# Modulated transformer block: latent causal attention and gated feed-forward with packed weights

A Trainium2 kernel in raw Bass, and a series of changes to it. Each change is traced through the code, then its result is given.

The kernel runs 1024 tokens as two halves of four 128-row tiles through modulated layer norm, latent attention and a gated feed-forward whose packed weights VectorE decodes group by group. TensorE writes the eight PSUM banks, with half 0's attention in banks 0 to 3 and half 1's in banks 4 to 7, where modulation products also live for a time. ScalarE evaluates exponentials and GELU and makes most high parts of split operands, while VectorE and GpSimd compute the low parts, statistics and residuals. Each engine has its own instruction stream, and counting semaphores such as `s_done`, `s_max` and `p_hi` order every exchange of a buffer or bank. The two halves are interleaved, so half 1's projections are issued among half 0's attention steps.

## The inputs

The reference program's inputs, by name, type and shape:

~~~text
L0_attn_x: float32 [1, 1024, 256]
L0_attn_W_to_kv: float32 [64, 256]
L0_attn_W_compress: float32 [32, 64]
L0_attn_ln_gamma: float32 [32]
L0_attn_ln_beta: float32 [32]
L0_attn_W_q_comp: float32 [32, 32]
L0_attn_W_kv_comp: float32 [64, 32]
L0_attn_W_comp2lat: float32 [64, 32]
L0_attn_W_out_res: float32 [256, 64]
L0_attn_b_out_res: float32 [256]
L0_ffn_gate_W_packed: int32 [2048, 128]
L0_ffn_gate_scales: float32 [2048, 8]
L0_ffn_up_W_packed: int32 [2048, 128]
L0_ffn_up_scales: float32 [2048, 8]
L0_ffn_down_W_packed: int32 [256, 1024]
L0_ffn_down_scales: float32 [256, 64]
L0_c: float32 [1, 256]
L0_wmod: float32 [256, 1536]
~~~

## The kernel

This version passes the check below. Parts that the changes do not touch are left out, as marked.

~~~python
from contextlib import ExitStack
import numpy as np
import concourse.bass as bass
from concourse import mybir
from concourse.alu_op_type import AluOpType as ALU
ACT = mybir.ActivationFunctionType
AX_X = mybir.AxisListType.X
F32 = mybir.dt.float32
F32R = mybir.dt.float32r
F16 = mybir.dt.float16
BF16 = mybir.dt.bfloat16
I32 = mybir.dt.int32
P = 128
T, D = 1024, 256
DLAT, DC = 64, 32
FF = 2048
TILES = T // P
HALF = 512
HT = HALF // P
KT = D // P
GROUPS = FF // (2 * P)
UNITS = 2 * GROUPS
WORDS = 3 * 2 * P
BLOCK = 32
REP = BLOCK // 2
EPS = 1e-5
SCALE = float(1.0 / np.sqrt(np.float32(DC)))
RSQRT_SEED = float(0x5F3759DF)
FP16_BIAS = 2.0 ** 14
C_ID, C_SELQ, C_SELK, C_MASK, C_MASKT, C_QM = 0, P, 2 * P, 3 * P, 4 * P, 5 * P
C_KM, C_OM, C_WM, C_N = C_QM + 1, C_QM + 2, C_QM + 3, C_QM + 4
A_KV, A_OUT, A_LAT, A_CMP, A_N = 0, D, 2 * D, 2 * D + 4 * DC, 2 * D + 5 * DC
QK = 3 * DC
OW = D + 2
B_QK, B_V, B_GAMMA, B_BETA, B_N = 0, 4 * DC, 5 * DC, 5 * DC + 1, 5 * DC + 2
SA, CA, GA, SB, CB, GB = range(6)
M_SA, M_CA, M_SB, M_CB, M_N = 0, 2, 4, 6, 8
RING = 3
N_LN1, N_LNC, N_LN2 = 0, 2, 4
DECODE_STEPS = 7
EARLY = 2
POOL_UNITS = 2 * (GROUPS - 1)
STEPS_AT_START = 11
H0_BLOCK = 5
H1_UNIT = 12
def build_block(nc, x, wmod, c_col, attn64, attn32, b_out, consts, rope, packed, scales, out):
    with ExitStack() as ctx:
        def sb(name, shape, dt=F32):
            return ctx.enter_context(nc.sbuf_tensor(name, shape, dt))
        def sem(name):
            return ctx.enter_context(nc.semaphore(name))
        ps = ctx.enter_context(nc.psum_tensor("ps", [P, 8, 512], F32))
        MODA_B, GA_B, WC_B, WO_B = 4, 5, 6, 7
        GATE, UP, Y = 0, 1, 2
        xres = sb("xres", [P, TILES, D])
        wmod_sb = sb("wmod_sb", [P, KT, 6 * D])
        c_sb = sb("c_sb", [P, KT])
        a64 = sb("a64", [DLAT, A_N])
# ... lines 59 to 66 left out
        silu_t = sb("silu_t", [P, 3, KT])
        silu = sb("silu", [P, KT])
        mods = sb("mods", [P, M_N])
        ga_t = sb("ga_t", [P, 2, D])
        ga_b = sb("ga_b", [P, D])
        gab = sb("gab", [P, D])
        gb_b = sb("gb_b", [P, D])
        wsum = sb("wsum", [DLAT, D])
        wo = sb("wo", [P, D])
        wo_hi = sb("wo_hi", [P, D], F32R)
        WOS = sb("WOS", [P, OW], F32R)
# ... lines 78 to 94 left out
        QS = sb("QS", [P, 2, HALF], F32R)
        KS = sb("KS", [P, T], F32R)
        VS = sb("VS", [P, TILES, 2, P], F32R)
# ... lines 98 to 100 left out
        PF = sb("PF", [P, RING, HALF])
        PH = sb("PH", [P, RING, HALF], F32R)
        PL = sb("PL", [P, RING, HALF], F32R)
        o_hi = sb("o_hi", [P, HALF], F32R)
        OS = sb("OS", [P, HALF], F32R)
        H = sb("H", [P, 2, 2, 2, HALF], F32R)
        dec_a = sb("dec_a", [P, WORDS], I32)
        dec_b = sb("dec_b", [P, WORDS], I32)
        WS = sb("WS", [P, 2, 2, 2, 3, 2 * P], F32R)
        wmod_flat = wmod_sb[:].rearrange("p k n -> p (k n)")
        gel = wmod_flat[:, 0:2 * HALF].rearrange("p (b n) -> p b n", b=2)
        inter = wmod_flat[:, 2 * HALF:4 * HALF].rearrange("p (b n) -> p b n", b=2)
        ys = wmod_flat[:, 4 * HALF:6 * HALF].rearrange("p (j d) -> p j d", j=HT)
        IS = sb("IS", [P, 2, 2, HALF], F32R)
# ... lines 115 to 131 left out
        modb_done = sem("modb_done")
        gb_done = sem("gb_done")
        gb_out = sem("gb_out")
        bias_done = sem("bias_done")
        sa_ready = sem("sa_ready")
        wcm_ready = sem("wcm_ready")
        wo_ready = sem("wo_ready")
        gab_ready = sem("gab_ready")
        modb_ready = sem("modb_ready")
# ... lines 141 to 149 left out
        cht_done = sem("cht_done")
        cht_ready = sem("cht_ready")
        qk_done = sem("qk_done")
        qkv_done = sem("qkv_done")
# ... lines 154 to 186 left out
        def bank(b, n=512, p0=0, p1=P):
            return ps[p0:p1, b, 0:n]
        def wgroup(g):
            return wbuf[:, g].rearrange("p e (m n) -> p e m n", m=3)
        def pieces(h):
            return [(j, c0, min(c0 + 512, P * (HT * h + j + 1)))
                    for j in range(HT) for c0 in range(0, P * (HT * h + j + 1), 512)]
        def first_col(h, b):
            return max(0, P * (b - HT * h))
        def blocks(h):
            return [(b, b + HT * h) for b in range(HT * (h + 1))]
        def all_blocks(h):
            return sum(len(blocks(g)) for g in range(h + 1))
        def v_views(h):
            v_ps = bank(4 * h + 1, HT * DC).rearrange("p (j d) -> p j d", j=HT).unsqueeze(2).to_broadcast([P, HT, 3, DC])
            return v_ps, [VS[:, HT * h:HT * (h + 1), a, 0:QK].rearrange("p j (r d) -> p j r d", r=3) for a in range(2)]
        def inter_low(engine, n, b, later=True):
# ... lines 204 to 209 left out
        def unit_banks(n):
            return (Y, Y + 1) if isinstance(n, int) and n == 1 else (GATE, UP)
        block = ctx.enter_context(nc.Block())
        @block.sync
        def _(sp):
            sp.dma_start(xres[:, 0:HT, :], x_d[:, 0:HT, :]).then_inc(x_in[0], 16)
            sp.dma_start(cst[:], consts).then_inc(cst_in, 16)
            sp.dma_start(wmod_sb[:, :, 0:2 * D], wmod_d[:, :, 0:2 * D]).then_inc(wmod_in[0], 16)
            sp.dma_start(xres[:, HT:, :], x_d[:, HT:, :]).then_inc(x_in[1], 16)
            sp.dma_start(wmod_sb[:, :, 2 * D:], wmod_d[:, :, 2 * D:]).then_inc(wmod_in[1], 16)
            sp.dma_start(rope_sb[:], rope).then_inc(rope_in, 16)
            for g in range(GROUPS):
                sp.dma_start(wbuf[:, g, 0, :].bitcast(I32), packed[g]).then_inc(grp_in[g], 16)
                sp.dma_start(wbuf[:, g, 1, :],
                             scales[g].unsqueeze(1).to_broadcast([P // REP, REP, WORDS])
                             ).then_inc(grp_in[g], 16)
            for i in range(0, TILES, 2):
# ... lines 227 to 230 left out
        def _(act):
            act.dma_start(c_sb[:], c_col).then_inc(c_in, 16)
            act.dma_start(a64[:], attn64).then_inc(a64_in, 16)
            act.dma_start(a32[:], attn32).then_inc(a32_in, 16)
            act.dma_start(bout_sb[:], b_out.unsqueeze(0).to_broadcast([P, D])).then_inc(bout_in, 16)
            act.wait_ge(c_in, 16)
            act.activation(silu_t[:, 0, :], c_sb[:], ACT.Exp, scale=-1.0).then_inc(silu_exp, 1)
            def norm1_out(h):
                act.wait_ge(t1_done, h + 1)
                if h == 1:
                    act.wait_ge(c_done, 1)
                for k in range(KT):
                    act.activation(xnT[:, k, :], bank(4 * h + k), ACT.Copy).then_inc(t1_ready, 1)
            def qk_high(h):
                act.wait_ge(sel_done, h + 1)
                if h == 1:
                    act.wait_ge(qk_ready, 2)
                for j in range(2):
                    act.activation(qk_h[:, j, :], bank(4 * h + 2 + j), ACT.Copy).then_inc(qk_hi, 1)
            def v_high(h):
                act.wait_ge(qkv_done, h + 1)
                v_ps, (v_hi, _) = v_views(h)
                act.activation(v_hi, v_ps, ACT.Copy).then_inc(v_hi_ready, 1)
            def max_rows(h):
                act.wait_ge(m_done, h + 1)
                act.activation(QS[QK:P, h, :], bank(4 * h + 3, HALF, QK, P), ACT.Copy, scale=1.0 / DC).then_inc(m_ready, 1)
            def exps(h, first, last):
                for b, k in blocks(h)[first:last]:
                    c0 = first_col(h, b)
                    act.wait_ge(st_done, k + 1)
                    if k >= RING:
                        act.wait_ge(p_lo, k - RING + 1)
                        act.wait_ge(pv_done, k - RING + 1)
                    src = ps[:, 4 * h + b % 3, c0:HALF]
                    act.activation(PF[:, k % RING, c0:], src, ACT.Exp, scale=SCALE).then_inc(p_full, 1)
                    act.activation(PH[:, k % RING, c0:], src, ACT.Exp, scale=SCALE).then_inc(p_hi, 1)
            def out_high(h):
                act.wait_ge(pv_done, all_blocks(h))
                if h == 1:
                    act.wait_ge(o_ready, 1)
                act.activation(o_hi[:], bank(4 * h + 3), ACT.Copy).then_inc(o_hi_ready, 1)
            def stage_h(h, parts):
                act.wait_ge(t2_done, h + 1)
# ... lines 274 to 279 left out
                                   scale=mods[:, M_CB + e:M_CB + e + 1]).then_inc(h_full, 1)
                for e in parts:
                    act.wait_ge(h_full, 2 * h + e + 1)
                    act.activation(H[:, h, 0, e, :], hfull[:, e, :], ACT.Copy).then_inc(h_hi, 1)
            def split_gu(G, g, static=True):
                if static and G < GROUPS:
                    act.wait_ge(dec_done, G + 1)
                if not static or G >= 2:
                    act.wait_ge(up_done, 2 * G - 2)
                par = G % 2 if static else g[1]
                src = wgroup(g if static else g[0])
                act.activation(WS[:, par, 0, :, 0:2, :], src[:, :, 0:2, :], ACT.Copy).then_inc(wgu_hi, 1)
            def split_d(G, g, static=True):
                if not static or G >= 2:
                    act.wait_ge(down_done, 2 * G - 2)
                par = G % 2 if static else g[1]
                src = wgroup(g if static else g[0])
                act.activation(WS[:, par, 0, :, 2, :], src[:, :, 2, :], ACT.Copy).then_inc(wd_hi, 1)
            def gelu(n, b, later=True):
                act.wait_ge(gate_done, n + 1)
                if later:
                    act.wait_ge(inter_done, n - 1)
                act.activation(gel[:, b, :], bank(unit_banks(n)[0]), ACT.Gelu_apprx_tanh).then_inc(gelu_done, 1)
            def inter_hi(n, b, later=True):
                act.wait_ge(inter_done, n + 1)
                if later:
                    act.wait_ge(down_done, n - 1)
                act.activation(IS[:, b, 0, :], inter[:, b, :], ACT.Copy).then_inc(i_hi, 1)
            norm1_out(0)
            v_high(0)
            qk_high(0)
            norm1_out(1)
            act.wait_ge(gb_done, 1)
            act.activation(gb_b[:], bank(WO_B)[:, D:2 * D], ACT.Copy).then_inc(gb_out, 1)
            max_rows(0)
            exps(0, 0, 3)
            split_gu(0, 0)
            split_d(0, 0)
            v_high(1)
            exps(0, 3, HT)
            out_high(0)
            qk_high(1)
            split_gu(1, 1)
            split_d(1, 1)
            max_rows(1)
            exps(1, 0, H0_BLOCK)
            stage_h(0, (0, 1))
            exps(1, H0_BLOCK, 2 * HT)
            for n in range(UNITS + 2):
                G = n // 2 + 1
                if n % 2 == 0 and G > 1:
                    split_gu(G, G % GROUPS)
                gelu(n, n % 2, n >= 2)
                if n == 0:
                    out_high(1)
                inter_hi(n, n % 2, n >= 2)
                if n % 2 and G > 1:
                    split_d(G, G % GROUPS)
                if n in (H1_UNIT, H1_UNIT + 1):
                    stage_h(1, (n - H1_UNIT,))
            with act.Fori(0, 3) as it:
                for j in range(4):
                    k = 2 + j // 2
                    if j % 2 == 0:
                        split_gu(2 * it + (GROUPS + k), (2 * it + k, k % 2), static=False)
                    n = 4 * it + (UNITS + 2 + j)
                    gelu(n, j % 2)
                    inter_hi(n, j % 2)
                    if j % 2:
                        split_d(2 * it + (GROUPS + k), (2 * it + k, k % 2), static=False)
            for n in range(2 * UNITS - 2, 2 * UNITS):
                gelu(n, n % 2)
                inter_hi(n, n % 2)
        @block.gpsimd
        def _(pool):
# ... lines 355 to 363 left out
            def rsqrt(k):
                pool.wait_ge(var_ready[k], 1)
                pool.tensor_tensor(rstd[:, k, :], var[:, k, :], power[:], ALU.pow).then_inc(rstd_ready[k], 1)
# ... lines 367 to 384 left out
            def low_gu(G, par, g):
                pool.wait_ge(wgu_hi, G + 1)
                pool.tensor_tensor(WS[:, par, 1, :, 0:2, :], wgroup(g)[:, :, 0:2, :],
                                   WS[:, par, 0, :, 0:2, :].bitcast(F32), ALU.subtract).then_inc(wgu_lo, 1)
            def low_d(G, par, g):
                pool.wait_ge(wd_hi, G + 1)
                pool.tensor_tensor(WS[:, par, 1, :, 2, :], wgroup(g)[:, :, 2, :],
                                   WS[:, par, 0, :, 2, :].bitcast(F32), ALU.subtract).then_inc(wd_lo, 1)
# ... lines 393 to 396 left out
            for n in range(POOL_UNITS):
                G = n // 2 + 1
# ... lines 399 to 410 left out
        def _(dve):
            steps = [0]
            def link(ins):
                steps[0] += 1
                ins.then_inc(chain, 1)
                dve.wait_ge(chain, steps[0])
# ... lines 417 to 427 left out
            def stats1(h):
                dve.wait_ge(x_in[h], 16)
                layer_stats(h, N_LN1 + h)
            def norm1(h):
                dve.wait_ge(rstd_ready[N_LN1 + h], 1)
                for j in range(HT):
                    i = HT * h + j
                    dve.tensor_scalar(xn[:, h, j, :], xres[:, i, :], mv[:, i, 0:1], rstd[:, N_LN1 + h, j:j + 1],
                                      ALU.subtract, ALU.mult).then_inc(x1n_ready, 1)
            def stats2(h):
                dve.wait_ge(x1_ready, HT * (h + 1))
                layer_stats(h, N_LN2 + h)
            def norm2(h, tiles):
                dve.wait_ge(rstd_ready[N_LN2 + h], 1)
                for j in tiles:
                    i = HT * h + j
                    dve.tensor_scalar(xn[:, h, j, :].rearrange("p (e k) -> p e k", e=2),
                                      xres[:, i, :].rearrange("p (k e) -> p e k", e=2),
                                      mv[:, i, 0:1], rstd[:, N_LN2 + h, j:j + 1],
                                      ALU.subtract, ALU.mult).then_inc(x2n_ready, 1)
            def compress(h):
                dve.wait_ge(c_done, h + 1)
                link(dve.tensor_tensor(cc[:, h], bank(4 * h + 2, HT * DC).rearrange("p (j d) -> p j d", j=HT),
                                       cbias[:].unsqueeze(1).to_broadcast([P, HT, DC]), ALU.add))
                link(dve.tensor_tensor(csq[:, h], cc[:, h], cc[:, h], ALU.mult))
                link(dve.tensor_reduce(var[:, N_LNC + h, :], csq[:, h], AX_X, ALU.add))
                dve.tensor_scalar(var[:, N_LNC + h, :], var[:, N_LNC + h, :], 1.0 / DC, EPS,
                                  ALU.mult, ALU.add).then_inc(var_ready[N_LNC + h], 1)
            def normc(h):
                dve.wait_ge(rstd_ready[N_LNC + h], 1)
                dve.tensor_tensor(csq[:, h], cc[:, h], rstd[:, N_LNC + h, :].unsqueeze(2).to_broadcast([P, HT, DC]),
                                  ALU.mult).then_inc(chat_ready, 1)
            def gamma_beta(h):
                dve.wait_ge(cht_done, h + 1)
                dve.wait_ge(a32_in, 16)
                if h == 1:
                    dve.wait_ge(qkv_done, 1)
                dve.tensor_scalar(chT[:], bank(4 * h + 3, HALF, 0, DC), a32[:, B_GAMMA:B_GAMMA + 1],
                                  a32[:, B_BETA:B_BETA + 1], ALU.mult, ALU.add).then_inc(cht_ready, 1)
            def rotate(h):
                dve.wait_ge(qk_done, h + 1)
                dve.wait_ge(rope_in, 16)
                if h == 1:
                    dve.wait_ge(sel_done, 1)
                dve.tensor_tensor(prod[:], bank(4 * h), rope_sb[:, HALF * h:HALF * (h + 1)], ALU.mult).then_inc(prod_ready, 1)
            def split_v(h):
                v_ps, (v_hi, v_lo) = v_views(h)
                dve.wait_ge(v_hi_ready, h + 1)
                dve.tensor_tensor(v_lo, v_ps, v_hi.bitcast(F32), ALU.subtract).then_inc(v_ready, 1)
            def split_qk(h):
                dst = (QS[0:QK, h, :], KS[0:QK, HALF * h:HALF * (h + 1)])
                for j in range(2):
                    dve.wait_ge(qk_hi, 2 * h + j + 1)
                    dve.scalar_tensor_tensor(dst[j], qk_h[0:QK, j, :].bitcast(F32), cst[0:QK, C_QM + j:C_QM + j + 1],
                                             bank(4 * h + 2 + j, HALF, 0, QK), ALU.mult, ALU.add).then_inc(qk_ready, 1)
            def row_max(h, first, last):
                base = len(pieces(0)) * h
                for q in range(first, last):
                    j, c0, c1 = pieces(h)[q]
                    dst = nmax_p[:, j, c0 // 512:c0 // 512 + 1] if h else nmax[:, j:j + 1]
                    dve.wait_ge(s_done, base + q + 1)
                    dve.tensor_reduce(dst, bank(4 * h + q % 3, c1 - c0), AX_X, ALU.max, negate=True).then_inc(s_max, 1)
                if h and last == len(pieces(h)):
                    dve.wait_ge(s_max, base + last)
                    dve.tensor_reduce(nmax[:, HT:], nmax_p[:], AX_X, ALU.min).then_inc(nm_ready, 1)
            def probs_low(h, first, last):
                for b, k in blocks(h)[first:last]:
                    c0 = first_col(h, b)
                    dve.wait_ge(p_full, k + 1)
                    dve.wait_ge(p_hi, k + 1)
                    if k >= RING:
                        dve.wait_ge(pv_done, k - RING + 1)
                    dve.tensor_tensor(PL[:, k % RING, c0:], PF[:, k % RING, c0:], PH[:, k % RING, c0:].bitcast(F32),
                                      ALU.subtract).then_inc(p_lo, 1)
            def out_stack(h):
                dve.wait_ge(o_hi_ready, h + 1)
                if h == 1:
                    dve.wait_ge(ao_done, HT)
                dve.scalar_tensor_tensor(OS[:], o_hi[:].bitcast(F32), cst[:, C_OM:C_OM + 1], bank(4 * h + 3),
                                         ALU.mult, ALU.add).then_inc(o_ready, 1)
            def residual1(h, tiles):
                dve.wait_ge(xres_ready, h + 1)
                for j in tiles:
                    i = HT * h + j
                    dve.wait_ge(ao_done, i + 1)
                    link(dve.reciprocal(rden[:, i:i + 1], ps[:, 4 * h + j, D:D + 1]))
                    dve.scalar_tensor_tensor(xres[:, i, :], ps[:, 4 * h + j, 0:D], rden[:, i:i + 1], xres[:, i, :],
                                             ALU.mult, ALU.add).then_inc(x1_ready, 1)
            def h_low(h, parts):
                for e in parts:
                    dve.wait_ge(h_hi, 2 * h + e + 1)
                    dve.tensor_tensor(H[:, h, 1, e, :], hfull[:, e, :], H[:, h, 0, e, :].bitcast(F32),
                                      ALU.subtract).then_inc(h_lo, 1)
            def decode(g, first=0, last=DECODE_STEPS):
                bits = wbuf[:, g, 0, :].bitcast(I32)
                vals = dec_a[:].bitcast(F16).rearrange("p (n e) -> p n e", e=2)
                if first == 0:
                    dve.wait_ge(grp_in[g], 32)
                    if g:
                        dve.wait_ge(dec_done, g)
                for s in range(first, last):
                    if s:
                        dve.wait_ge(chain, steps[0])
                    steps[0] += s < DECODE_STEPS - 1
                    if s == 0:
                        dve.tensor_scalar(dec_a[:], bits, 0xFF, None, ALU.bitwise_and).then_inc(chain, 1)
                    elif s == 1:
                        dve.tensor_scalar(dec_b[:], dec_a[:], 4097.0, None, ALU.mult).then_inc(chain, 1)
                    elif s == 2:
                        dve.tensor_scalar(dec_a[:], dec_b[:], 0x70007, 9, ALU.bitwise_and,
                                          ALU.logical_shift_left).then_inc(chain, 1)
                    elif s == 3:
                        dve.tensor_scalar(dec_b[:], dec_b[:], 0x80008, 12, ALU.bitwise_and,
                                          ALU.logical_shift_left).then_inc(chain, 1)
                    elif s == 4:
                        dve.tensor_tensor(dec_a[:], dec_a[:], dec_b[:], ALU.bitwise_or).then_inc(chain, 1)
                    elif s == 5:
                        dve.scalar_tensor_tensor(wbuf[:, g, 0, :], vals[:, :, 0], FP16_BIAS, wbuf[:, g, 1, :],
                                                 ALU.mult, ALU.mult).then_inc(chain, 1)
                    else:
                        dve.scalar_tensor_tensor(wbuf[:, g, 1, :], vals[:, :, 1], FP16_BIAS, wbuf[:, g, 1, :],
                                                 ALU.mult, ALU.mult).then_inc(dec_done, 1)
            def decode_more(first, last):
                for s in range(first, min(last, DECODE_STEPS * (GROUPS - EARLY))):
                    decode(EARLY + s // DECODE_STEPS, s % DECODE_STEPS, s % DECODE_STEPS + 1)
            def steps_before(n):
                return STEPS_AT_START + n if n <= 3 else STEPS_AT_START + 3 + 7 * (n - 3) // 2
# ... lines 555 to 561 left out
            def scale_out(h):
                for j in range(HT):
                    if j < 2:
                        dve.wait_ge(half_done, h + 1)
                    else:
                        dve.wait_ge(down_done, UNITS * (h + 1))
                    src = ps[:, Y + j // 2, D * (j % 2):D * (j % 2 + 1)]
                    dve.tensor_tensor(ys[:, j, :], src, gb_b[:], ALU.mult).then_inc(ys_ready, 1)
                    if h == 1 and j:
                        residual2(h, j - 1)
            def residual2(h, j):
                xt = xres[:, HT * h + j, :]
                dve.wait_ge(ys_ready, HT * h + j + 1)
                dve.tensor_tensor(xt, ys[:, j, :], xt, ALU.add).then_inc(y_ready, 1)
# ... lines 576 to 578 left out
            link(dve.reciprocal(silu_t[:, 2, :], silu_t[:, 1, :]))
            dve.tensor_tensor(silu[:], c_sb[:], silu_t[:, 2, :], ALU.mult).then_inc(silu_ready, 1)
            norm1(0)
            dve.wait_ge(wc_done, 1)
            wc_ps = bank(WC_B, KT * DC).rearrange("p (k d) -> p k d", k=KT)
            link(dve.tensor_reduce(wc_mean[:], wc_ps, AX_X, ALU.add))
            link(dve.tensor_scalar(wc_mean[:], wc_mean[:], 1.0 / DC, None, ALU.mult))
            link(dve.tensor_tensor(wcc[:], wc_ps, wc_mean[:].unsqueeze(2).to_broadcast([P, KT, DC]), ALU.subtract))
            stats1(1)
            dve.wait_ge(moda_done, 1)
            dve.tensor_copy(mods[:, M_SA:M_SA + KT], bank(MODA_B)[:, M_SA:M_SA + KT]).then_inc(sa_ready, 1)
            link(dve.tensor_scalar(mods[:, M_CA:M_CA + KT], bank(MODA_B)[:, M_CA:M_CA + KT], 1.0, None, ALU.add))
            for k in range(KT):
                dve.tensor_scalar(wcm[:, k, :], wcc[:, k, :], mods[:, M_CA + k:M_CA + k + 1], None,
                                  ALU.mult).then_inc(wcm_ready, 1)
            def gate_floor(dst, src, tmp):
                link(dve.tensor_scalar(tmp[:, 0, :], src, 0.0, 2.0, ALU.is_ge, ALU.mult))
                link(dve.tensor_scalar(tmp[:, 0, :], tmp[:, 0, :], -1.0, None, ALU.add))
                link(dve.tensor_tensor(tmp[:, 1, :], src, tmp[:, 0, :], ALU.mult))
                link(dve.scalar_tensor_tensor(dst, tmp[:, 1, :], 0.25, tmp[:, 0, :], ALU.max, ALU.mult))
            dve.wait_ge(bias_done, 1)
            link(dve.tensor_copy(cbias[:], bank(WC_B)[:, 64:64 + DC]))
            norm1(1)
            compress(0)
            decode(0, 0, 2)
            normc(0)
            decode(0, 2, 4)
            gamma_beta(0)
            decode(0, 4, 5)
            rotate(0)
            dve.wait_ge(ga_done, 1)
            gate_floor(ga_b[:], bank(GA_B, D), ga_t)
            dve.wait_ge(bout_in, 16)
            dve.tensor_tensor(gab[:], ga_b[:], bout_sb[:], ALU.mult).then_inc(gab_ready, 1)
            split_v(0)
            split_qk(0)
            dve.wait_ge(wo_done, 1)
            link(dve.tensor_tensor(wo[:], bank(WO_B, D), ga_b[:], ALU.mult))
            link(dve.tensor_copy(wo_hi[:], wo[:]))
            dve.scalar_tensor_tensor(WOS[:, 0:D], wo_hi[:].bitcast(F32), cst[:, C_WM:C_WM + 1], wo[:],
                                     ALU.mult, ALU.add).then_inc(wo_ready, 1)
            dve.wait_ge(modb_done, 1)
            modb = bank(WC_B)[:, D:D + M_N]
            dve.tensor_copy(mods[:, M_SB:M_SB + KT], modb[:, M_SB:M_SB + KT]).then_inc(modb_ready, 1)
            dve.tensor_scalar(mods[:, M_CB:M_CB + KT], modb[:, M_CB:M_CB + KT], 1.0, None, ALU.add).then_inc(modb_ready, 1)
            row_max(0, 0, HT)
            compress(1)
            decode(0, 5)
            normc(1)
            probs_low(0, 0, 1)
            gamma_beta(1)
            probs_low(0, 1, 3)
            decode(1, 0, 2)
            rotate(1)
            split_v(1)
            decode(1, 2, 4)
            probs_low(0, 3, HT)
            decode(1, 4)
            out_stack(0)
            decode_more(0, 2)
            split_qk(1)
            row_max(1, 0, len(pieces(1)))
            residual1(0, range(HT))
            probs_low(1, 0, 1)
            stats2(0)
            probs_low(1, 1, 3)
            norm2(0, range(HT))
            probs_low(1, 3, H0_BLOCK)
            decode_more(2, 5)
            h_low(0, (0, 1))
            for b in range(H0_BLOCK, 2 * HT):
                probs_low(1, b, b + 1)
                decode_more(b, b + 1)
            decode_more(8, STEPS_AT_START)
            for n in range(UNITS + 2):
                inter_full(n, n % 2, n >= 2)
                if n == 0:
                    out_stack(1)
                elif n >= POOL_UNITS:
                    if n == POOL_UNITS:
                        dve.wait_ge(i_lo, n)
                    inter_low(dve, n, n % 2)
                if n < 2:
                    residual1(1, (2 * n, 2 * n + 1))
                elif n == 2:
                    stats2(1)
                elif n in (H1_UNIT - 3, H1_UNIT - 2):
                    first = 2 * (n - H1_UNIT + 3)
                    norm2(1, (first, first + 1))
                elif n in (H1_UNIT + 1, H1_UNIT + 2):
                    h_low(1, (n - H1_UNIT - 1,))
                elif n == UNITS - 1:
                    gate_floor(gb_b[:], gb_b[:], ga_t)
                decode_more(steps_before(n), steps_before(n + 1))
            scale_out(0)
            for j in range(HT):
                residual2(0, j)
            with dve.Fori(0, 3) as it:
                for j in range(4):
                    n = 4 * it + (UNITS + 2 + j)
                    inter_full(n, j % 2)
# ... lines 680 to 686 left out
        def _(pe):
            def mm(o, lhsT, rhs, start=True, stop=True):
                return pe.matmul(o, lhsT, rhs, start=start, stop=stop)
            def products(o, pairs):
                for k, (a, b) in enumerate(pairs):
                    last = mm(o, a, b, k == 0, k == len(pairs) - 1)
                return last
            def mod_columns(o, vec, paired):
                for k in range(KT):
                    base = vec * D + (k if paired else k * P)
                    step = 2 if paired else 1
                    for kt in range(KT):
                        last = mm(o[:, k:k + 1], wmod_sb[:, kt, base:base + step * (P - 1) + 1:step],
                                  silu[:, kt:kt + 1], kt == 0, kt == KT - 1)
                return last
            def stay_warm(b, count):
                for _ in range(count):
                    mm(bank(b), idle[:, 0:P], idle[:])
            pe.wait_ge(idle_ready, 1)
            stay_warm(WC_B, 14)
            pe.wait_ge(a64_in, 16)
            for k in range(KT):
                last = mm(bank(WC_B)[:, DC * k:DC * (k + 1)], a64[:, A_KV + P * k:A_KV + P * (k + 1)],
                          a64[:, A_CMP:A_CMP + DC])
            last.then_inc(wc_done, 1)
            pe.wait_ge(wsum_ready, 1)
            mm(bank(WO_B, D), a64[:, A_LAT:A_LAT + 4 * DC], wsum[:]).then_inc(wo_done, 1)
            stay_warm(MODA_B, 5)
            pe.wait_ge(silu_ready, 1)
            pe.wait_ge(wmod_in[0], 16)
            mod_columns(bank(MODA_B)[:, M_SA:M_SA + KT], SA, False)
            mod_columns(bank(MODA_B)[:, M_CA:M_CA + KT], CA, False).then_inc(moda_done, 1)
            def transpose1(h):
                pe.wait_ge(cst_in, 16)
                if h == 1:
                    pe.wait_ge(wcm_ready, KT)
                    pe.wait_ge(gab_ready, 1)
                for j in range(HT):
                    pe.wait_ge(x1n_ready, HT * h + j + 1)
                    for k in range(KT):
                        last = pe.transpose(ps[:, 4 * h + k, P * j:P * (j + 1)], xn[:, h, j, P * k:P * (k + 1)], ident)
                last.then_inc(t1_done, 1)
            def project_c(h):
                if h == 1:
                    pe.wait_ge(modb_ready, 2)
                pe.wait_ge(wcm_ready, KT)
                pe.wait_ge(t1_ready, KT * (h + 1))
                for j in range(HT):
                    last = products(ps[:, 4 * h + 2, DC * j:DC * (j + 1)],
                                    [(xnT[:, k, P * j:P * (j + 1)], wcm[:, k, :]) for k in range(KT)])
                last.then_inc(c_done, 1)
            def transpose_c(h):
                pe.wait_ge(chat_ready, h + 1)
                if h == 1:
                    pe.wait_ge(gb_out, 1)
                for j in range(HT):
                    last = pe.transpose(ps[0:DC, 4 * h + 3, P * j:P * (j + 1)], csq[:, h, j, :], ident)
                last.then_inc(cht_done, 1)
            def project_qkv(h):
                pe.wait_ge(cht_ready, h + 1)
                pe.wait_ge(a32_in, 16)
                mm(bank(4 * h), a32[:, B_QK:B_QK + 4 * DC], chT[:]).then_inc(qk_done, 1)
                for j in range(HT):
                    last = mm(ps[:, 4 * h + 1, DC * j:DC * (j + 1)], chT[:, P * j:P * (j + 1)], a32[:, B_V:B_V + DC])
                last.then_inc(qkv_done, 1)
            def stack_qk(h):
                pe.wait_ge(prod_ready, h + 1)
                mm(bank(4 * h + 2), cst[:, C_SELQ:C_SELQ + P], prod[:])
                mm(bank(4 * h + 3), cst[:, C_SELK:C_SELK + P], prod[:]).then_inc(sel_done, 1)
            def scores(h, first, last):
                pe.wait_ge(qk_ready, 2 * (h + 1))
                pe.wait_ge(bf_ready, 2)
                pe.wait_ge(v_ready, h + 1)
                base = len(pieces(0)) * h
                for q in range(first, last):
                    j, c0, c1 = pieces(h)[q]
                    if q >= 3:
                        pe.wait_ge(s_max, base + q - 2)
                    i = HT * h + j
                    o = bank(4 * h + q % 3, c1 - c0)
                    diag = c1 == P * (i + 1)
                    last = mm(o, QS[0:QK, h, P * j:P * (j + 1)], KS[0:QK, c0:c1], True, not diag)
                    if diag:
                        last = mm(o[:, c1 - c0 - P:], identb[:], maskb[:, 0, :], False, True)
                    last.then_inc(s_done, 1)
            def max_rows(h):
                if h == 0:
                    pe.wait_ge(s_max, len(pieces(0)))
                else:
                    pe.wait_ge(nm_ready, 1)
                for j in range(HT):
                    i = HT * h + j
                    last = mm(ps[QK:P, 4 * h + 3, P * j:P * (j + 1)], nmax[:, i:i + 1].to_broadcast([P, DC]), ident)
                last.then_inc(m_done, 1)
            def key_scores(h, b, k):
                c0 = first_col(h, b)
                pe.wait_ge(m_ready, h + 1)
                pe.wait_ge(ones_ready, 6)
                if b >= 3:
                    pe.wait_ge(p_full, k - 2)
                    pe.wait_ge(p_hi, k - 2)
                diag = b >= HT * h
                last = mm(ps[:, 4 * h + b % 3, c0:HALF], KS[:, P * b:P * (b + 1)], QS[:, h, c0:], True, not diag)
                if diag:
                    last = mm(ps[:, 4 * h + b % 3, c0:c0 + P], identb[:], maskb[:, 1, :], False, True)
                last.then_inc(st_done, 1)
            def attend(h, b, k):
                c0 = first_col(h, b)
                pe.wait_ge(p_hi, k + 1)
                pe.wait_ge(p_lo, k + 1)
                end = len(blocks(h)) - 1
                for q, (v, p) in enumerate(((0, PH), (0, PL), (1, PH))):
                    last = mm(ps[:, 4 * h + 3, c0:HALF], VS[:, b, v, :], p[:, k % RING, c0:], b == 0 and q == 0, b == end and q == 2)
                last.then_inc(pv_done, 1)
            def output(h):
                pe.wait_ge(o_ready, h + 1)
                pe.wait_ge(wo_ready, 1)
                for j in range(HT):
                    mm(ps[:, 4 * h + j, 0:OW], OS[:, P * j:P * (j + 1)], WOS[:]).then_inc(ao_done, 1)
            def transpose2(h):
                for j in range(HT):
                    pe.wait_ge(x2n_ready, HT * h + j + 1)
                    for k in range(KT):
                        last = pe.transpose(ps[:, 4 * h + k, P * j:P * (j + 1)], xn[:, h, j, P * k:P * (k + 1)], ident)
                last.then_inc(t2_done, 1)
            def gate_up(n, G, h, par, e, first=False, later=True):
# ... lines 813 to 819 left out
                for m, (dst, done) in enumerate(zip(banks, (gate_done, up_done))):
                    if later:
                        pe.wait_ge((gelu_done, inter_done)[m], n)
                    products(bank(dst), [(WS[:, par, a, k, m, P * e:P * (e + 1)], H[:, h, b, k, :])
                                         for a, b in ((0, 0), (0, 1), (1, 0)) for k in range(2)]).then_inc(done, 1)
            def down(n, G, h, par, e, first=False, last=False, any_h=None):
                pe.wait_ge(i_hi, n + 1)
                if e == 0:
                    pe.wait_ge(wd_hi, G + 1)
                    pe.wait_ge(wd_lo, G + 1)
                if first and h == 1:
                    pe.wait_ge(ys_ready, HT)
                for m in range(2):
                    for q, (a, b) in enumerate(((0, 0), (1, 0), (0, 1))):
                        if b and m == 0:
                            pe.wait_ge(i_lo, n + 1)
                        for j in range(2):
                            ins = mm(ps[:, Y + m, D * j:D * (j + 1)], IS[:, e, b, P * (2 * m + j):P * (2 * m + j + 1)],
                                     WS[:, par, a, e, 2, :], first and q == j == 0, last and q == 2 and j == 1)
                    if last and m == 0:
                        ins.then_inc(half_done, 1)
                ins.then_inc(down_done, 1)
            transpose1(0)
            stay_warm(2, 4)
            pe.wait_ge(sa_ready, 1)
            products(bank(WC_B)[:, 64:64 + DC], [(mods[:, M_SA + k:M_SA + k + 1].to_broadcast([P, P]), wcc[:, k, :])
                                               for k in range(KT)]).then_inc(bias_done, 1)
            project_c(0)
            pe.wait_ge(wmod_in[1], 16)
            products(bank(GA_B, D), [(silu[:, k:k + 1].to_broadcast([P, P]), wmod_sb[:, k, GA * D:(GA + 1) * D])
                                   for k in range(KT)]).then_inc(ga_done, 1)
            stay_warm(3, 4)
            transpose_c(0)
            stay_warm(0, 3)
            project_qkv(0)
            stack_qk(0)
            transpose1(1)
            for m, vec in ((M_SB, SB), (M_CB, CB)):
                last = mod_columns(bank(WC_B)[:, D + m:D + m + KT], vec, True)
            last.then_inc(modb_done, 1)
            stay_warm(0, 4)
            scores(0, 0, HT)
            pe.wait_ge(wo_ready, 1)
            products(bank(WO_B)[:, D:2 * D], [(silu[:, k:k + 1].to_broadcast([P, P]), wmod_sb[:, k, GB * D:(GB + 1) * D])
                                              for k in range(KT)]).then_inc(gb_done, 1)
            project_c(1)
            max_rows(0)
            key_scores(0, 0, 0)
            key_scores(0, 1, 1)
            transpose_c(1)
            key_scores(0, 2, 2)
            attend(0, 0, 0)
            key_scores(0, 3, 3)
            attend(0, 1, 1)
            project_qkv(1)
            attend(0, 2, 2)
            attend(0, 3, 3)
            stack_qk(1)
            output(0)
            scores(1, 0, len(pieces(1)))
            max_rows(1)
            for b, k in blocks(1):
                key_scores(1, b, k)
                if b >= 2:
                    attend(1, b - 2, k - 2)
                if b == H0_BLOCK - 1:
                    transpose2(0)
            gate_up(0, 0, 0, 0, 0, first=True, later=False)
            attend(1, b - 1, k - 1)
            attend(1, b, k)
            for n in range(1, UNITS + 3):
                gate_up(n, n // 2, n // UNITS, n // 2 % 2, n % 2, first=n == UNITS, later=n > 1)
                if n == 1:
                    output(1)
                elif n == H1_UNIT:
                    transpose2(1)
                d = n - 2
                if d >= 0:
                    down(d, d // 2, d // UNITS, d // 2 % 2, d % 2, first=d % UNITS == 0, last=d == UNITS - 1)
            with pe.Fori(0, 3) as it:
                for j in range(4):
                    u, d = 3 + j, 1 + j
                    gate_up(4 * it + (UNITS + u), 2 * it + (GROUPS + u // 2), 1, u // 2 % 2, u % 2)
                    down(4 * it + (UNITS + d), 2 * it + (GROUPS + d // 2), 1, d // 2 % 2, d % 2)
            n = 2 * UNITS - 1
            gate_up(n, n // 2, 1, n // 2 % 2, 1)
            for d in (n - 2, n - 1, n):
                down(d, d // 2, 1, d // 2 % 2, d % 2, last=d == n)
def kernel(**inputs):
    import concourse.bacc as bacc
    from concourse.bass_utils import run_bass_kernel_spmd as run
# ... lines 911 to 938 left out
    def by_group(w):
        k = w.shape[1]
        return w.reshape(GROUPS, P, 2, k).transpose(0, 3, 2, 1).reshape(GROUPS, k, 2 * P)
    def down_by_group(w):
        return w.T.reshape(GROUPS, -1, D)
# ... lines 944 to 957 left out
    args = [nc.dram_tensor(k, v.shape, mybir.dt.from_np(v.dtype), kind="ExternalInput").ap() for k, v in ins.items()]
    out = nc.dram_tensor("out", (1, T, D), F32, kind="ExternalOutput").ap()
# ... lines 960 to 962 left out
~~~

## The check

Each version is built for the chip and then run in the instruction-level simulator with its race detector on. The run must end, and the outputs must be finite and agree with the reference within bounds. A version can fail by a data race (a PSUM bank conflict among them), a semaphore race, a deadlock, NaN or inf, wrong values, a read of memory that it has not written, or a refusal by the build. The simulator fills memory that was never written with NaN and refuses most reads of bytes that still belong to an earlier tile.

## Change 1, to the kernel above

~~~diff
--- before.py
+++ after.py
@@ -738,7 +738,7 @@
             def transpose_c(h):
                 pe.wait_ge(chat_ready, h + 1)
                 if h == 1:
-                    pe.wait_ge(gb_out, 1)
+                    pe.wait_ge(wo_ready, 1)
                 for j in range(HT):
                     last = pe.transpose(ps[0:DC, 4 * h + 3, P * j:P * (j + 1)], csq[:, h, j, :], ident)
                 last.then_inc(cht_done, 1)
~~~

The change makes `transpose_c(1)` wait for `wo_ready` in place of `gb_out` before it writes bank 7. Two things are to be checked: whether the ScalarE copy of `bank(WO_B)[:, D:2 * D]` into `gb_b` is ordered before `transpose_c(1)` overwrites that bank, and whether the later `gate_floor(gb_b[:], gb_b[:], ga_t)` on VectorE is ordered after the write of `gb_b`.

Bank 7 is `WO_B`, and for h = 1 `transpose_c` writes `ps[0:DC, 4 * h + 3, ...]`, the same bank, over all 512 columns. `wo_ready` rises once, and PE has already waited for it before the `gb_done` products, so the new line neither blocks nor orders the copy. ScalarE, however, issues the copy into `gb_b` just ahead of `max_rows(0)`, whose activation increments `m_ready`. PE issues `key_scores(0, 0, 0)`, with `pe.wait_ge(m_ready, h + 1)`, before `transpose_c(1)`.

The Trainium skill's page on PSUM gives ScalarE's queue as strict FIFO and has an attached increment fire on completion. `m_ready` at 1 therefore places the copy's read of bank 7 before the transposes.

VectorE calls `gate_floor(gb_b[:], gb_b[:], ga_t)` at n = `UNITS - 1` = 15. Long before that, `probs_low(0, 0, 1)` waits for `p_full` and `p_hi` at 1, which `exps(0, 0, 3)` raises behind the copy in the same ScalarE queue. The write of `gb_b` is thus ordered ahead of `gate_floor` without `gb_out`.

Verdict: it passes the check.

Result: the version passed the check.

## Change 2, on top of change 1

~~~diff
--- before.py
+++ after.py
@@ -309,15 +309,14 @@
             v_high(0)
             qk_high(0)
             norm1_out(1)
+            max_rows(0)
+            exps(0, 0, HT)
             act.wait_ge(gb_done, 1)
-            act.activation(gb_b[:], bank(WO_B)[:, D:2 * D], ACT.Copy).then_inc(gb_out, 1)
-            max_rows(0)
-            exps(0, 0, 3)
+            act.activation(gb_b[:], bank(WO_B, D), ACT.Copy).then_inc(gb_out, 1)
+            out_high(0)
+            v_high(1)
             split_gu(0, 0)
             split_d(0, 0)
-            v_high(1)
-            exps(0, 3, HT)
-            out_high(0)
             qk_high(1)
             split_gu(1, 1)
             split_d(1, 1)
@@ -622,29 +621,30 @@
             dve.tensor_copy(mods[:, M_SB:M_SB + KT], modb[:, M_SB:M_SB + KT]).then_inc(modb_ready, 1)
             dve.tensor_scalar(mods[:, M_CB:M_CB + KT], modb[:, M_CB:M_CB + KT], 1.0, None, ALU.add).then_inc(modb_ready, 1)
             row_max(0, 0, HT)
+            decode(0, 5)
             compress(1)
-            decode(0, 5)
+            decode(1, 0, 2)
             normc(1)
             probs_low(0, 0, 1)
             gamma_beta(1)
             probs_low(0, 1, 3)
-            decode(1, 0, 2)
+            decode(1, 2, 3)
+            probs_low(0, 3, HT)
+            decode(1, 3, 4)
+            out_stack(0)
             rotate(1)
             split_v(1)
-            decode(1, 2, 4)
-            probs_low(0, 3, HT)
-            decode(1, 4)
-            out_stack(0)
-            decode_more(0, 2)
+            residual1(0, range(HT))
+            decode(1, 4, 5)
             split_qk(1)
             row_max(1, 0, len(pieces(1)))
-            residual1(0, range(HT))
+            decode(1, 5)
             probs_low(1, 0, 1)
             stats2(0)
             probs_low(1, 1, 3)
             norm2(0, range(HT))
             probs_low(1, 3, H0_BLOCK)
-            decode_more(2, 5)
+            decode_more(0, 5)
             h_low(0, (0, 1))
             for b in range(H0_BLOCK, 2 * HT):
                 probs_low(1, b, b + 1)
@@ -854,16 +854,13 @@
             project_qkv(0)
             stack_qk(0)
             transpose1(1)
+            stay_warm(0, 2)
+            scores(0, 0, HT)
             for m, vec in ((M_SB, SB), (M_CB, CB)):
                 last = mod_columns(bank(WC_B)[:, D + m:D + m + KT], vec, True)
             last.then_inc(modb_done, 1)
-            stay_warm(0, 4)
-            scores(0, 0, HT)
-            pe.wait_ge(wo_ready, 1)
-            products(bank(WO_B)[:, D:2 * D], [(silu[:, k:k + 1].to_broadcast([P, P]), wmod_sb[:, k, GB * D:(GB + 1) * D])
-                                              for k in range(KT)]).then_inc(gb_done, 1)
+            max_rows(0)
             project_c(1)
-            max_rows(0)
             key_scores(0, 0, 0)
             key_scores(0, 1, 1)
             transpose_c(1)
@@ -871,11 +868,15 @@
             attend(0, 0, 0)
             key_scores(0, 3, 3)
             attend(0, 1, 1)
-            project_qkv(1)
+            pe.wait_ge(cht_ready, 2)
+            products(bank(WO_B, D), [(silu[:, k:k + 1].to_broadcast([P, P]), wmod_sb[:, k, GB * D:(GB + 1) * D])
+                                     for k in range(KT)]).then_inc(gb_done, 1)
             attend(0, 2, 2)
             attend(0, 3, 3)
+            project_qkv(1)
+            output(0)
+            pe.wait_ge(gb_out, 1)
             stack_qk(1)
-            output(0)
             scores(1, 0, len(pieces(1)))
             max_rows(1)
             for b, k in blocks(1):
~~~

The change reorders the attention phase on three engines, issuing `scores(0, 0, HT)` before the `modb_done` matmuls and the `gb_done` products later, into columns `0:D` of `WO_B`. Two things are to be checked: whether bank 7 is free from the `gb_done` products until the copy into `gb_b` ends, and whether the `s_max` wait in `scores(0, 0, HT)` can be met given VectorE's wait on `modb_done`.

`transpose_c(1)` writes bank 7, and `gamma_beta(1)` reads it and brings `cht_ready` to 2, the value PE waits for before the `gb_done` products. ScalarE copies `bank(WO_B, D)` after `gb_done`. Until `pe.wait_ge(gb_out, 1)`, PE writes only bank 3 (`attend`), banks 4 and 5 (`project_qkv(1)`) and banks 0 to 3 (`output(0)`). `stack_qk(1)`, the next writer of bank 7, stands behind that wait. Bank 7 is free over this span.

`pieces(0)` has four entries, and `scores` waits from q = 3 on for `s_max` at `base + q - 2` = 0 + 3 - 2 = 1. Only `row_max(0, 0, HT)` can raise `s_max` that early. On VectorE that call still stands after `dve.wait_ge(modb_done, 1)`. The sole increment of `modb_done` is now on the `mod_columns` matmul issued after `scores(0, 0, HT)`.

PE issues pieces 0, 1 and 2 and stops at q = 3 with `s_max` at 0. VectorE stops with `modb_done` at 0, so `row_max` never starts. Each waits for an increment behind the other's wait, and ScalarE's `max_rows(0)` is left waiting for `m_done`.

Verdict: it deadlocks.

Result: the version deadlocked.

~~~text
DeadlockException: Deadlock detected!
simulate(): machine quiescent with 60 timeline(s) still parked — deadlock:
  core 0 I-104: parked on SemWait { wait: SyncWait { sync_type: semaphore, id: 172, ant_name: Some("m_done"), wait_mode: sem_ge_imm, wait_value: Some(1), wait_reg: None }, receive_overhead_ns: 8 }
  core 0 I-106: parked on DeviceAcquire { device: Engine { engine: Activation, component: WAIT_STAGE }, role: OTHER, parts: DeviceParts { mask: 65535, mode: 0 } }
  core 0 I-107: parked on DeviceAcquire { device: Engine { engine: Activation, component: WAIT_STAGE }, role: OTHER, parts: DeviceParts { mask: 65535, mode: 0 } }
  core 0 I-109: parked on DeviceAcquire { device: Engine { engine: Activation, component: WAIT_STAGE }, role: OTHER, parts: DeviceParts { mask: 65535, mode: 0 } }
[cut]
~~~

## Change 3, on top of change 1

~~~diff
--- before.py
+++ after.py
@@ -617,6 +617,7 @@
             link(dve.tensor_copy(wo_hi[:], wo[:]))
             dve.scalar_tensor_tensor(WOS[:, 0:D], wo_hi[:].bitcast(F32), cst[:, C_WM:C_WM + 1], wo[:],
                                      ALU.mult, ALU.add).then_inc(wo_ready, 1)
+            row_max(0, 0, HT)
             dve.wait_ge(modb_done, 1)
             modb = bank(WC_B)[:, D:D + M_N]
             dve.tensor_copy(mods[:, M_SB:M_SB + KT], modb[:, M_SB:M_SB + KT]).then_inc(modb_ready, 1)
@@ -628,23 +629,23 @@
             probs_low(0, 0, 1)
             gamma_beta(1)
             probs_low(0, 1, 3)
-            decode(1, 0, 2)
+            decode(1, 2, 3)
+            probs_low(0, 3, HT)
+            decode(1, 3, 4)
+            out_stack(0)
             rotate(1)
             split_v(1)
-            decode(1, 2, 4)
-            probs_low(0, 3, HT)
-            decode(1, 4)
-            out_stack(0)
-            decode_more(0, 2)
+            residual1(0, range(HT))
+            decode(1, 4, 5)
             split_qk(1)
             row_max(1, 0, len(pieces(1)))
-            residual1(0, range(HT))
+            decode(1, 5)
             probs_low(1, 0, 1)
             stats2(0)
             probs_low(1, 1, 3)
             norm2(0, range(HT))
             probs_low(1, 3, H0_BLOCK)
-            decode_more(2, 5)
+            decode_more(0, 5)
             h_low(0, (0, 1))
             for b in range(H0_BLOCK, 2 * HT):
                 probs_low(1, b, b + 1)
@@ -854,6 +855,8 @@
             project_qkv(0)
             stack_qk(0)
             transpose1(1)
+            stay_warm(0, 2)
+            scores(0, 0, HT)
             for m, vec in ((M_SB, SB), (M_CB, CB)):
                 last = mod_columns(bank(WC_B)[:, D + m:D + m + KT], vec, True)
             last.then_inc(modb_done, 1)
~~~

The change adds a `row_max(0, 0, HT)` and a `scores(0, 0, HT)` ahead of the existing ones, and rearranges VectorE's `decode`, `rotate(1)`, `split_v(1)` and `residual1(0)` calls. Two things are to be checked: whether every step of `decode` for group 1 is issued once and in order, and whether the counts of `s_done` and `s_max` still match the waits in `scores` and `row_max`.

After `decode(0, 5)`, VectorE's calls for group 1 are `decode(1, 2, 3)`, `decode(1, 3, 4)`, `decode(1, 4, 5)` and `decode(1, 5)`. Steps 0 and 1 are gone, so step 2 masks what group 0 left in `dec_b`. That spoils group 1's weights, but it is issued only after `gamma_beta(1)`.

Each `scores(0, 0, HT)` adds 4 to `s_done` and each `row_max(0, 0, HT)` adds 4 to `s_max`. Both reach 8, while half 1's waits still count from base = 4. A collision comes before either matters.

The first `row_max` reads piece q = 3 from bank 3 % 3 = 0 once `s_done` is 4. PE, having issued that piece, runs eight `mod_columns` matmuls into bank 6 and then `stay_warm(0, 4)` into bank 0, with no wait between. Its last wait, `s_max` at 1, covers only the read of piece 0. The new `row_max` waits only for `s_done`, which the added `scores` raises ahead of `stay_warm`, so nothing orders its bank 0 read against `stay_warm`. The Trainium skill's PSUM page makes such an overlap a hardware error.

Verdict: it fails with a data race.

Result: the version failed with a data race.

~~~text
PsumBankConflict: PSUM bank conflict (core 0): DVE READ(ps) and the earlier PE WRITE(ps) both use PSUM bank 0, partitions 0-31, and nothing orders them: the earlier instruction is PE instruction #102 and engine DVE is only synchronized with PE instructions through #90. Two engines may not access one 2048-byte PSUM bank within the same 32-partition quadrant at the same time, reads included and whether or not their bytes overlap (here partitions 0-127 on PE and 0-127 on DVE): the bank is one single-ported RAM per partition and the hardware does not arbitrate. On trn2 the NEFF runs to completion and NRT reports TRAINIUM_NC_ERROR_TYPE_PSUM_COLLISION (NRT_EXEC_COMPLETED_WITH_ERR, code 1004), a colliding read can return corrupted data and a colliding Activation or DVE write is mostly dropped; measured for every pairing of a PE write, an Activation read or write and a DVE read or write in one block, clean across quadrants and across banks. Order the two with a semaphore wait, or put them on different banks. (neuron-cc's scheduler fences such pairs, in a pass concourse does not run; Tile serializes the accesses to each PSUM bank.)
[cut]
~~~

## Change 4, on top of change 1

~~~diff
--- before.py
+++ after.py
@@ -309,15 +309,14 @@
             v_high(0)
             qk_high(0)
             norm1_out(1)
+            max_rows(0)
+            exps(0, 0, HT)
             act.wait_ge(gb_done, 1)
-            act.activation(gb_b[:], bank(WO_B)[:, D:2 * D], ACT.Copy).then_inc(gb_out, 1)
-            max_rows(0)
-            exps(0, 0, 3)
+            act.activation(gb_b[:], bank(WO_B, D), ACT.Copy).then_inc(gb_out, 1)
+            out_high(0)
+            v_high(1)
             split_gu(0, 0)
             split_d(0, 0)
-            v_high(1)
-            exps(0, 3, HT)
-            out_high(0)
             qk_high(1)
             split_gu(1, 1)
             split_d(1, 1)
@@ -617,34 +616,35 @@
             link(dve.tensor_copy(wo_hi[:], wo[:]))
             dve.scalar_tensor_tensor(WOS[:, 0:D], wo_hi[:].bitcast(F32), cst[:, C_WM:C_WM + 1], wo[:],
                                      ALU.mult, ALU.add).then_inc(wo_ready, 1)
+            row_max(0, 0, HT)
             dve.wait_ge(modb_done, 1)
             modb = bank(WC_B)[:, D:D + M_N]
             dve.tensor_copy(mods[:, M_SB:M_SB + KT], modb[:, M_SB:M_SB + KT]).then_inc(modb_ready, 1)
             dve.tensor_scalar(mods[:, M_CB:M_CB + KT], modb[:, M_CB:M_CB + KT], 1.0, None, ALU.add).then_inc(modb_ready, 1)
-            row_max(0, 0, HT)
+            decode(0, 5)
             compress(1)
-            decode(0, 5)
+            decode(1, 0, 2)
             normc(1)
             probs_low(0, 0, 1)
             gamma_beta(1)
             probs_low(0, 1, 3)
-            decode(1, 0, 2)
+            decode(1, 2, 3)
+            probs_low(0, 3, HT)
+            decode(1, 3, 4)
+            out_stack(0)
             rotate(1)
             split_v(1)
-            decode(1, 2, 4)
-            probs_low(0, 3, HT)
-            decode(1, 4)
-            out_stack(0)
-            decode_more(0, 2)
+            residual1(0, range(HT))
+            decode(1, 4, 5)
             split_qk(1)
             row_max(1, 0, len(pieces(1)))
-            residual1(0, range(HT))
+            decode(1, 5)
             probs_low(1, 0, 1)
             stats2(0)
             probs_low(1, 1, 3)
             norm2(0, range(HT))
             probs_low(1, 3, H0_BLOCK)
-            decode_more(2, 5)
+            decode_more(0, 5)
             h_low(0, (0, 1))
             for b in range(H0_BLOCK, 2 * HT):
                 probs_low(1, b, b + 1)
@@ -854,16 +854,13 @@
             project_qkv(0)
             stack_qk(0)
             transpose1(1)
+            stay_warm(0, 2)
+            scores(0, 0, HT)
             for m, vec in ((M_SB, SB), (M_CB, CB)):
                 last = mod_columns(bank(WC_B)[:, D + m:D + m + KT], vec, True)
             last.then_inc(modb_done, 1)
-            stay_warm(0, 4)
-            scores(0, 0, HT)
-            pe.wait_ge(wo_ready, 1)
-            products(bank(WO_B)[:, D:2 * D], [(silu[:, k:k + 1].to_broadcast([P, P]), wmod_sb[:, k, GB * D:(GB + 1) * D])
-                                              for k in range(KT)]).then_inc(gb_done, 1)
+            max_rows(0)
             project_c(1)
-            max_rows(0)
             key_scores(0, 0, 0)
             key_scores(0, 1, 1)
             transpose_c(1)
@@ -871,11 +868,15 @@
             attend(0, 0, 0)
             key_scores(0, 3, 3)
             attend(0, 1, 1)
-            project_qkv(1)
+            pe.wait_ge(cht_ready, 2)
+            products(bank(WO_B, D), [(silu[:, k:k + 1].to_broadcast([P, P]), wmod_sb[:, k, GB * D:(GB + 1) * D])
+                                     for k in range(KT)]).then_inc(gb_done, 1)
             attend(0, 2, 2)
             attend(0, 3, 3)
+            project_qkv(1)
+            output(0)
+            pe.wait_ge(gb_out, 1)
             stack_qk(1)
-            output(0)
             scores(1, 0, len(pieces(1)))
             max_rows(1)
             for b, k in blocks(1):
~~~

The change reorders the attention phase on three engines, with `row_max(0, 0, HT)` ahead of the `modb_done` wait and the `gb_done` products later, into columns `0:D` of `WO_B`. Two things are to be checked: whether `scores(0, 0, HT)` and `row_max(0, 0, HT)` can both finish before `modb_done`, and whether bank 7 is free from the `gb_done` products until the copy into `gb_b` ends.

`scores(0, 0, HT)` writes pieces 0 to 2 into banks 0 to 2 without waiting for `s_max`, and piece 3 into bank 0 once `s_max` is 1. On VectorE `row_max(0, 0, HT)` now stands before `dve.wait_ge(modb_done, 1)`, and its first reduction waits only for `s_done` at 1. Piece 0 therefore gives `s_done` 1, the reduction gives `s_max` 1, and piece 3 follows and brings `s_done` to 4. Both calls end with nothing taken from `modb_done`, whose matmuls PE issues next. `max_rows(0)` then waits for `s_max` at 4.

Bank 7 holds the transposes until `gamma_beta(1)` reads them and brings `cht_ready` to 2, which PE awaits before the `gb_done` products. ScalarE reaches its copy after `exps(0, 0, HT)`. The last block there needs `st_done` 4, `p_lo` 1 and `pv_done` 1, and PE's share of these is issued before the products. `v_high(1)` and `rotate(1)`, which wait for `project_qkv(1)`, now stand behind `exps(0, 0, HT)` and `probs_low(0, 3, HT)`, so `attend(0, 3, 3)` can run ahead of `project_qkv(1)`. Up to `pe.wait_ge(gb_out, 1)` PE writes banks 3, 4, 5 and then 0 to 3. `stack_qk(1)`, which overwrites bank 7, comes after that wait.

Verdict: it passes the check.

Result: the version passed the check.

## Change 5, on top of change 4

~~~diff
--- before.py
+++ after.py
@@ -621,6 +621,7 @@
             modb = bank(WC_B)[:, D:D + M_N]
             dve.tensor_copy(mods[:, M_SB:M_SB + KT], modb[:, M_SB:M_SB + KT]).then_inc(modb_ready, 1)
             dve.tensor_scalar(mods[:, M_CB:M_CB + KT], modb[:, M_CB:M_CB + KT], 1.0, None, ALU.add).then_inc(modb_ready, 1)
+            row_max(0, 0, HT)
             decode(0, 5)
             compress(1)
             decode(1, 0, 2)
~~~

The change adds a second `row_max(0, 0, HT)` on VectorE, after the copies into `mods` and before `decode(0, 5)`. Two things are to be checked: whether banks 0 to 2 and `nmax` hold what each reader expects while this call, `max_rows(0)` and `key_scores(0, ...)` run, and whether the `s_max` count still matches the waits in `scores(1, ...)` and `row_max(1, ...)`.

The earlier `row_max(0, 0, HT)`, ahead of the `modb_done` wait, already fills `nmax[:, 0:4]` and brings `s_max` to 4. That releases PE's `max_rows(0)`, issued right after the `modb_done` matmuls, and its matmuls read `nmax[:, i:i + 1]`. The added call writes the same columns. Its first reduction waits for `s_done` at 1, long met since `s_done` is 4, and VectorE's latest news from PE is `modb_done`, raised before `max_rows(0)`. No wait puts PE's read of `nmax[:, 0:1]` before the new write, so the two race.

The written value is also wrong: bank 0 now holds piece 3, while q = 0 takes its first 128 columns as piece 0. `key_scores(0, 0, 0)` may overwrite bank 0 during these reads as well, but it waits for `m_ready`, which follows PE's `max_rows(0)`, so `nmax` is met first.

`s_max` stands at 8 after the second call. `scores(1, ...)` waits for 5 to 9 at q = 3 to 7, so four of its five waits are met before half 1's reductions, a later fault.

Verdict: it fails with a data race.

Result: the version failed with a data race.

~~~text
RaceCondition: Single-core race (core 0)
WRITE(nmax) without proper synchronization with prior op READ(nmax) which is PE instruction #99, but this WRITE is only synchronized with PE instructions through #98.
Prior Instruction I-1382 :  PE Matmult wait:S[s_max]>=4 out=[dt.float32@ps_set+394752:[[4096, 32], [1, 128]]] in=[dt.float32@cst_set:[[644, 128], [1, 128]], dt.float32@nmax_set:[[8, 128], [0, 32]]] start_tensor_calc=True stop_tensor_calc=True tile_size=(128, 32) tile_position=(0, 96) 
Current Instruction I-748 : DVE TensorReduce wait:S[s_done]>=1 out=[dt.float32@nmax_set:[[8, 128], [1, 1]]] in=[dt.float32@ps_set:[[4096, 128], [1, 128]]] op=AluOpType.max axis=AxisListType.X negate=True  update:S[s_max]++1
~~~
